# A change to a kernel

A Trainium2 kernel in raw Bass. Each change is traced through the code before it is run; then its result is given, and at the end why.

## The inputs

From the reference program:

~~~python
kernel_name = 'mk_seq_postln_d1_jaxref_r4_9fe9e4'
~~~

The reference program's inputs, by name, type and shape:

~~~text
L0_attn_X: float32 [8, 512, 256]
L0_attn_Wq: float32 [512, 256]
L0_attn_Wk: float32 [512, 256]
L0_attn_Wv: float32 [512, 256]
L0_attn_Wo: float32 [256, 512]
L0_attn_lq1: float32 [16, 16]
L0_attn_lk1: float32 [16, 16]
L0_attn_lq2: float32 [16, 16]
L0_attn_lk2: float32 [16, 16]
L0_attn_rms_scale: float32 [32]
L0_ffn_norm_gamma: float32 [256]
L0_ffn_slot_norm_gamma: float32 [256]
L0_ffn_slot_embeds: float32 [8, 128, 256]
L0_ffn_w1: float32 [8, 256, 1024]
L0_ffn_b1: float32 [8, 1024]
L0_ffn_w2: float32 [8, 1024, 256]
L0_ffn_b2: float32 [8, 256]
~~~

## The kernel

This version passes the check below. Parts that the changes do not touch are left out, as marked.

~~~python
import numpy as np
import concourse.bass as bass
from concourse import mybir
from contextlib import ExitStack
F32 = mybir.dt.float32
F32R = mybir.dt.float32r
ALU = mybir.AluOpType
ACT = mybir.ActivationFunctionType
AX = mybir.AxisListType
DBG = None
NB, N, D = 8, 512, 256
H, DH, DV = 16, 16, 32
E, S, HID = 8, 128, 1024
M = E * S
HD = H * DV
P = 128
NT, DC, HG = N // P, D // P, HD // P
STEPS = 2 * HG
HC = HID // P
LAMBDA_INIT = 0.8
EPS = 1e-5
NEG = -1e30
# ... lines 23 to 29 stand in the diff
    assert not any(queues.values()), queues
    return out
def phase1_schedules():
    def score(s):
        return [("A", s, u) for u in range(10)]
    def exponentials(s):
        return [("B", s, u) for u in range(5)]
    def values(s):
# ... lines 38 to 44 stand in the diff
        turn += woven(STEP_ORDER, {
            "p": values(s - 1), "B": exponentials(s), "a": score(s + 2) if s + 2 < STEPS else [],
            "T": [("T", s + 1, 0)], "S": [("SQ", s // 2 - 1, 0)] if s and s % 2 == 0 else []})
    last = STEPS - 1
# ... lines 49 to 60 stand in the diff
U_UNITS = [x for x in TURN if x[0] == "SL" or (x[0] in ("PVS", "PVV") and x[2] == NT - 1)]
NW, NS, NU = len(W_UNITS), len(S_UNITS), len(U_UNITS)
assert NW % 2 == 0 and NS % 2 == 0 and NU % 2 == 0
assert W_FIRST[-2:] == W_UNITS[-2:]
def w_reader(unit):
    return W_READER[unit[0]]
def u_reader(unit):
    return "act" if unit[0] == "SL" or unit[1] % 2 == 0 else "dve"
def read_by(units, reader, who, upto):
    return sum(reader(x) == who for x in units[:upto])
# ... lines 71 to 78 left out
def layer(nc, t, out, stop_after=3):
    ctx = ExitStack()
    with ctx:
# ... lines 82 to 84 left out
        def place(name, shape, dt, at):
            size = 4 * int(np.prod(shape[1:]))
            return nc.alloc_sbuf_tensor_at(name, shape, dt, offset=at), at + (size + 31) // 32 * 32
        def keep(name, shape, dt=F32):
            tensor, top[0] = place(name, shape, dt, top[0])
            return tensor
        ident = keep("ident", [P, P])
        powers = keep("powers", [P, 8])
        eps_col = keep("eps_col", [P, 1])
# ... lines 94 to 101 stand in the diff
        w_o = [keep(f"w_o{hl}", [P, HG, D], F32R) for hl in range(2)]
        sn_t = [keep(f"sn_t{hl}", [P, DC, M], F32R) for hl in range(2)]
        gamma = keep("gamma", [P, D])
        q_stack = keep("q_stack", [P, H, N], F32R)
        k_stack = keep("k_stack", [P, H, N], F32R)
        v_sb = keep("v_sb", [P, NT, HD])
        xn_t = [keep(f"xn_t{hl}", [P, DC, N], F32R) for hl in range(2)]
        x_raw = keep("x_raw", [P, DC, N])
        x_res = keep("x_res", [P, NT, D])
        m_col = keep("m_col", [P, STEPS, 16])
        m_row = keep("m_row", [16, 2, P], F32R)
        stat = keep("stat", [P, NT, 6])
# ... lines 114 to 120 stand in the diff
        x_t, stage, on, disp, e_c, xn = [], [], [], [], [], []
        for hl in range(2):
            tensor, at = place(f"x_t{hl}", [P, DC, N], F32R, at)
            x_t.append(tensor)
        for k in range(3):
            tensor, at = place(f"stage{k}", [P, 2, N], F32R, at)
            stage.append(tensor)
        for hl in range(2):
            tensor, at = place(f"on{hl}", [P, HG, N], F32R, at)
# ... lines 130 to 133 left out
            tensor, at = place(f"disp{hl}", [P, NT, M], F32R, at)
            disp.append(tensor)
        for k in range(2):
            tensor, at = place(f"e_c{k}", [P, M], F32, at)
            e_c.append(tensor)
        assert at <= top[0]
        r_at = top[0]
# ... lines 141 to 147 stand in the diff
            tensor, a3 = place(f"xn{hl}", [P, NT, D], F32R, a3)
            xn.append(tensor)
        ed_t, a3 = place("ed_t", [P, 4, N], F32, a3)
        assert max(a2, a3) <= nc.sbuf_usable_end, (max(a2, a3), nc.sbuf_usable_end)
        raw_at = p_at
        w_qk_raw, raw_at = place("w_qk_raw", [P, 2, DC, HD], F32, raw_at)
        w_v_raw, raw_at = place("w_v_raw", [P, DC, HD], F32, raw_at)
        w_o_raw, raw_at = place("w_o_raw", [P, HG, D], F32, raw_at)
        slot_raw, raw_at = place("slot_raw", [P, E, D], F32, raw_at)
        slot_n, raw_at = place("slot_n", [P, E, D], F32, raw_at)
        slot_gamma, raw_at = place("slot_gamma", [P, D], F32, raw_at)
        rms_col, raw_at = place("rms_col", [P, 1], F32, raw_at)
        lam_in, raw_at = place("lam_in", [P, 4, HG, DH], F32, raw_at)
# ... lines 161 to 164 left out
        qk_scr = nc.dram_tensor("qk_scr", [2, 2, HD, N], F32, **({"kind": DBG} if DBG else {})).ap()
# ... lines 166 to 170 left out
        def lo_part(eng, lo, src, hi):
            return eng.tensor_tensor(lo, src, hi.bitcast(F32), ALU.subtract)
# ... lines 173 to 181 left out
        with nc.Block() as block:
# ... lines 183 to 189 left out
            def _(dve):
                v = nc.vector
                n = [0]
                def link(ins):
                    n[0] += 1
                    ins.then_inc(pro_dve, 1)
                    dve.wait_ge(pro_dve, n[0])
# ... lines 197 to 223 left out
                for e in range(E):
                    ins = v.scalar_tensor_tensor(slot_n[:, e], slot_raw[:, e], small[:, 16 + e:17 + e],
# ... lines 226 to 233 left out
            def _(pool):
# ... lines 235 to 237 left out
                nc.gpsimd.memset(small[:, 40:48], 0.5).then_inc(pro_pool, 1)
# ... lines 239 to 243 left out
            def _(act):
                act.wait_ge(pro_dve, 4)
                nc.scalar.activation(lam_sum[:], lam_sum[:], ACT.Exp).then_inc(pro_act, 1)
                for k, (c, g) in enumerate(SN_UNITS):
                    act.wait_ge(pro_pe, k + 1)
                    nc.scalar.activation(sn_t[0][:, c, 512 * g:512 * g + 512], sn_bank(k), ACT.Copy)\
                        .then_inc(pro_act, 1)
            @block.tensor
            def _(pe):
                pe.wait_ge(pro_dve, slot_ready)
                for k, (c, g) in enumerate(SN_UNITS):
                    for e in range(4):
# ... lines 256 to 266 stand in the diff
        stage_out = [sem(f"stage_out{k}") for k in range(3)]
        m_row_in = [sem(f"m_row_in{k}") for k in range(2)]
        slots_out = [sem(f"slots_out{k}") for k in range(DC)]
        ec_out = [sem(f"ec_out{k}") for k in range(2)]
        STAGE_USES = [len(range(k, 8, 3)) for k in range(3)]
        stacks = (q_stack, k_stack)
        STACK_PARTS = ((0, 0, 1), (0, 1, 0))
        def ahead(i):
            return isinstance(i, int)
        def w_seq(i, kind, a, b=0):
            return (W_FIRST if ahead(i) else W_UNITS).index((kind, a, b))
        def s_seq(kind, a, b=0):
            return S_UNITS.index((kind, a, b))
        def u_seq(kind, a, b=NT - 1):
# ... lines 281 to 283 left out
        def w_unit(i, n):
            return w_bank(n if ahead(i) else n + len(W_FIRST))
# ... lines 286 to 289 left out
        def w_made(i, n):
            return w_ready, n + 1 if ahead(i) else len(W_FIRST) + i * NW + n + 1
# ... lines 292 to 298 left out
        def w_by_act(i, n):
            return w_by(i, n, "act", w_act, W_ACT)
        def w_reused(i, n):
            return n >= 2 or not ahead(i)
        def w_free(i, n):
            before = (W_FIRST if ahead(i) else W_UNITS)[n - 2]
            by = w_by_dve if w_reader(before) == "dve" else w_by_act
            return by(i, max(n - 1, 0))
        def u_by_dve(i, n):
            return u_dve, i * U_DVE + read_by(U_UNITS, u_reader, "dve", n) + START
        def u_by_act(i, n):
            return u_act, i * U_ACT + read_by(U_UNITS, u_reader, "act", n) + START
        def u_free(i, n):
            by = u_by_dve if u_reader(U_UNITS[n - 2]) == "dve" else u_by_act
            return by(i, max(n - 1, 0))
        def s_by_act(i, n):
# ... lines 315 to 320 stand in the diff
                mm = nc.tensor.matmul
                def products(out, pairs):
                    for k, (stationary, moving) in enumerate(pairs):
                        last = mm(out, stationary, moving, start=k == 0, stop=k == len(pairs) - 1)
                    return last
                def turn(i, schedule):
                    for kind, a, b in schedule:
                        if kind == "QK":
                            qk, hg = a // HG, a % HG
                            if a == 0:
                                pe.wait_ge(xt_split, 2 * (i + 1) + 2)
                            n = w_seq(i, kind, a)
                            if w_reused(i, n):
                                pe.wait_ge(*w_free(i, n))
                            products(w_unit(i, n), [
                                (w_qk[x][:, qk, c, P * hg:P * hg + P], x_t[y][:, c, :])
                                for c in range(DC) for x, y in PARTS]).then_inc(w_ready, 1)
                        elif kind == "VP":
                            n = w_seq(i, kind, a)
                            if w_reused(i, n):
                                pe.wait_ge(*w_free(i, n))
                            products(w_unit(i, n), [
                                (x_t[x][:, c, P * a:P * a + P], w_v[y][:, c, :])
# ... lines 344 to 350 stand in the diff
                            r, hg = 64 * (a % 2), a // 2
                            for h, qt, col in A_PIECES[b]:
                                keys = P * (qt + 1)
                                last = mm(w_unit(i, n)[:, col:col + keys],
                                          q_stack[r:r + 49, 4 * hg + h, P * qt:P * qt + P],
                                          k_stack[r:r + 49, 4 * hg + h, 0:keys], start=True, stop=True)
                            last.then_inc(w_ready, 1)
                        elif kind == "T":
                            n = w_seq(i, kind, a)
                            if w_reused(i, n):
                                pe.wait_ge(*w_free(i, n))
                            pe.wait_ge(*w_by_dve(i, 0 if a == 1 else w_seq(i, "A", a, 9) + 1))
                            nc.tensor.transpose(w_unit(i, n)[0:16, 0:P], m_col[:, a, :], ident[:])\
                                .then_inc(w_ready, 1)
                        elif kind == "B":
# ... lines 366 to 369 left out
                            r, hg = 64 * (a % 2), a // 2
# ... lines 371 to 378 left out
                            last.then_inc(s_ready, 1)
                        elif kind in ("PVS", "PVV"):
                            n = u_seq(kind, a, NT - 1)
                            if b == 0:
                                pe.wait_ge(masked, i * 5 * STEPS + 5 * (a + 1))
                                pe.wait_ge(*u_free(i, n))
                            hg = a // 2
                            for h in range(4):
                                unit, col = p_piece(h, b)
                                q0 = P * b
                                stationary = (ones[:] if kind == "PVS" else
                                              v_sb[:, b, DV * (4 * hg + h):DV * (4 * hg + h) + DV])
                                last = mm(u_bank(n)[DV * h:DV * h + DV, q0:N], stationary,
                                          p_sb[a % 2][:, unit, col:col + N - q0],
                                          start=b == 0, stop=b == NT - 1, skip_group_check=True)
                            if b == NT - 1:
                                last.then_inc(u_ready, 1)
                        elif kind == "MS":
# ... lines 397 to 421 stand in the diff
                            if w_reused(i, n):
                                pe.wait_ge(*w_free(i, n))
                            if a == 0:
                                pe.wait_ge(on_ready, i * HG + HG)
                            for k in range(2):
                                qt = 2 * a + k
                                last = products(w_unit(i, n)[:, D * k:D * k + D], [
                                    (on[x][:, hg, P * qt:P * qt + P], w_o[y][:, hg, :])
                                    for hg in range(HG) for x, y in PARTS])
                            last.then_inc(w_ready, 1)
                        elif kind == "XNT":
                            n = w_seq(i, kind, a)
                            if w_reused(i, n):
                                pe.wait_ge(*w_free(i, n))
                            pe.wait_ge(xn_ready, 2 * i + 1)
# ... lines 437 to 439 left out
                            last.then_inc(w_ready, 1)
                        elif kind == "L2":
                            n = s_seq(kind, a)
                            pe.wait_ge(*s_free(i, n))
                            if a == 0:
                                pe.wait_ge(*w_by_dve(i, w_seq(i, "XNT", 1) + 1))
# ... lines 446 to 450 left out
                            last.then_inc(s_ready, 1)
                        elif kind == "L1":
# ... lines 453 to 458 left out
                            last.then_inc(s_ready, 1)
                        elif kind == "TD":
                            n = w_seq(i, kind, a)
                            if w_reused(i, n):
                                pe.wait_ge(*w_free(i, n))
# ... lines 464 to 467 left out
                            last.then_inc(w_ready, 1)
                        elif kind == "SL":
                            n = u_seq(kind, a, b)
                            pe.wait_ge(*u_free(i, n))
                            if b == 0:
                                pe.wait_ge(*w_by_dve(i, w_seq(i, "TD", 4 * a + 3) + 1))
                            if (a, b) == (0, 0):
                                pe.wait_ge(xn_ready, 2 * i + 2)
                            products(u_bank(n), [
                                (xn[x][:, k, P * b:P * b + P], disp[y][:, k, 512 * a:512 * a + 512])
                                for k in range(NT) for x, y in PARTS]).then_inc(u_ready, 1)
# ... lines 479 to 482 left out
            def _(sp):
                def turn(i, schedule):
                    for kind, a, b in schedule:
                        if kind == "XL":
                            if not ahead(i):
                                sp.wait_ge(xt_split, 2 * (i + 1))
                                sp.nop(nofuse=True)
                            sp.dma_start(x_raw[:], t["x_t"][bass.ds(i + 1, 1)].rearrange(
                                "o (c p) n -> p (o c) n", p=P)).then_inc(xt_in, 16)
                            if not ahead(i):
                                sp.dma_start(x_res[:], t["x"][bass.ds(i, 1)].rearrange(
# ... lines 494 to 514 stand in the diff
                            r = 64 * (a % 2) + 49
                            sp.dma_start(q_stack[r:r + 1, 4 * (a // 2):4 * (a // 2) + 4, :].bitcast(F32)
                                         .rearrange("p h (k n) -> p (h k) n", n=P),
                                         m_row[:, a % 2, :].bitcast(F32)).then_inc(m_row_in[a % 2], 16)
                        elif kind == "XNT" and a == 0:
                            sp.wait_ge(x_ready, i + 1)
                            sp.nop(nofuse=True)
                            sp.dma_start(x_scr[bass.ds(i, 1)].rearrange("o p k d -> p (o k) d"), x_res[:])\
                                .then_inc(x_out, 16)
                        elif kind == "SL":
                            sp.wait_ge(*u_by_act(i, u_seq(kind, a, b) + 1))
                            sp.nop(nofuse=True)
# ... lines 527 to 537 left out
                    sp.wait_ge(xn_ready, 2 * i + 2)
# ... lines 539 to 542 left out
                    for k in range(2):
                        sp.wait_ge(ec_out[k], 32 * i + 32)
                        sp.nop(nofuse=True)
                    sp.wait_ge(x_out, 16 * i + 16)
                    sp.nop(nofuse=True)
                turn(-1, FIRST)
                with sp.Fori(0, NB) as i:
                    turn(i, TURN)
                sp.wait_ge(m_row_in[0], 64 * NB + 16)
            @block.scalar
            def _(act):
                ac = nc.scalar.activation
                def turn(i, schedule):
                    for kind, a, b in schedule:
# ... lines 557 to 567 stand in the diff
                        elif kind == "T":
                            act.wait_ge(*w_made(i, n))
                            ac(m_row[:, a % 2, :], w_unit(i, n)[0:16, 0:P], ACT.Copy).then_inc(w_act, 1)
                        elif kind == "B":
                            n = s_seq(kind, a, b)
                            if b == 0 and a >= 2:
                                act.wait_ge(u_ready, i * NU + 2 * (a - 1))
                            act.wait_ge(s_ready, i * NS + n + 1)
                            ac(p_sb[a % 2][:, b, :], s_unit(n).rearrange("p k n -> p (k n)"), ACT.Exp,
                               scale=float(DH) ** -0.5).then_inc(s_done, 1)
                        elif kind in ("PVS", "PVV") and a % 2 == 0 and b == NT - 1:
                            n = u_seq(kind, a)
                            if kind == "PVS":
                                act.wait_ge(o_squared, i * HG + a // 2 + START)
                            act.wait_ge(u_ready, i * NU + n + 1)
                            ac(o_tmp[:, 0 if kind == "PVS" else 1, :], u_bank(n), ACT.Copy)\
                                .then_inc(u_act, 1)
                        elif kind == "SQ":
                            act.wait_ge(o_ready, i * HG + a + 1)
                            ac(o_sq[:, a, :], o_sq[:, a, :], ACT.Square, scale=EPS ** 0.5)
# ... lines 588 to 597 stand in the diff
                        elif kind == "L2":
                            n = s_seq(kind, a)
                            act.wait_ge(gneg_ready, i * 4 + a + 1)
                            for k in range(2):
                                mt = 2 * a + k
                                if mt >= 4:
                                    act.wait_ge(w_ready, i * NW + w_seq(i, "TD", mt - 4) + 1)
                                last = ac(ed_t[:, mt % 4, :], s_unit(n)[:, k, :], ACT.Exp,
                                          bias=small[:, 16 + mt:17 + mt],
                                          accum_out=small[:, 24 + mt:25 + mt])
                            last.then_inc(s_done, 1)
                        elif kind == "L1":
# ... lines 610 to 613 left out
                            ac(e_c[a % 2][:], s_unit(n).rearrange("p k n -> p (k n)"), ACT.Exp,
                               bias=small[:, 44 + a:45 + a],
                               accum_out=small[:, 48 + a:49 + a]).then_inc(s_done, 1)
                        elif kind == "TD":
                            if a == 0:
                                for k in range(3):
                                    act.wait_ge(stage_out[k], 16 * (i + 2) * STAGE_USES[k])
                            act.wait_ge(*w_made(i, n))
                            ac(disp[0][:, :, P * a:P * a + P], w_unit(i, n).rearrange("p (k m) -> p k m", m=P),
                               ACT.Copy).then_inc(td_hi, 1)
                        elif kind == "SL":
# ... lines 625 to 627 left out
                            act.wait_ge(u_ready, i * NU + n + 1)
                            ac(slots[:, b, :], u_bank(n), ACT.Copy).then_inc(u_act, 1)
# ... lines 630 to 635 left out
            def _(pool):
                g = nc.gpsimd
                def turn(i, schedule):
                    for kind, a, b in schedule:
                        if kind == "B":
                            pool.wait_ge(*s_by_act(i, s_seq(kind, a, b) + 1))
# ... lines 642 to 653 left out
                        elif kind == "SQ":
                            pool.wait_ge(squares, i * HG + a + 1)
                            g.tensor_tensor(o_sq[:, a, :], o_sq[:, a, :], o_tmp[:, 1, :], ALU.add)\
                                .then_inc(o_squared, 1)
                        elif kind == "WO" and a == 1:
# ... lines 659 to 663 left out
                            g.tensor_tensor(small[:, 4:8], small[:, 0:4], powers[:, 0:4], ALU.pow)\
                                .then_inc(rstd_ready, 1)
                            pool.wait_ge(sq_ready, i + 1)
                            g.tensor_tensor(small[:, 56:60], sumsq[:], powers[:, 4:8], ALU.pow)\
                                .then_inc(norm_ready, 1)
# ... lines 669 to 673 left out
            def _(dve):
                v = nc.vector
                LINKS = 24
                def turn(i, schedule):
                    n_links = [0]
                    def link(ins):
                        n_links[0] += 1
                        ins.then_inc(chain_d, 1)
                        dve.wait_ge(chain_d, i * LINKS + n_links[0])
                    for kind, a, b in schedule:
                        if kind in W_READER:
                            n = w_seq(i, kind, a, b)
                        if kind == "XS":
                            if not ahead(i):
                                dve.wait_ge(u_ready, i * NU + u_seq("PVV", STEPS - 2) + 1)
                            dve.wait_ge(xt_in, 16 * (i + 1) + 16)
                            v.tensor_copy(x_t[0][:], x_raw[:]).then_inc(xt_split, 1)
# ... lines 691 to 698 stand in the diff
                            dve.nop(nofuse=True)
                            for h, qt, col in A_PIECES[b]:
                                keys = P * (qt + 1)
                                last = v.tensor_tensor_reduce(
                                    out=w_unit(i, n)[:, col:col + keys], in0=w_unit(i, n)[:, col:col + keys],
                                    in1=mask_a[:, N - keys:N], scale=1.0, scalar=-3e38, op0=ALU.add,
                                    op1=ALU.max, accum_out=m_col[:, a, 4 * h + qt:4 * h + qt + 1])
                            last.then_inc(w_dve, 1)
                        elif kind == "PVS" and a % 2 and b == NT - 1:
                            n = u_seq(kind, a)
                            dve.wait_ge(*u_by_act(i, n))
                            dve.wait_ge(u_ready, i * NU + n + 1)
                            v.tensor_tensor(o_sq[:, a // 2, :], o_tmp[:, 0, :], u_bank(n), ALU.mult)
                            v.tensor_tensor(o_tmp[:, 1, :], o_tmp[:, 1, :], u_bank(n), ALU.mult)\
                                .then_inc(u_dve, 1)
                        elif kind == "PVV" and a % 2 and b == NT - 1:
                            n, hg = u_seq(kind, a), a // 2
                            dve.wait_ge(*u_by_dve(i, n))
                            dve.wait_ge(u_ready, i * NU + n + 1)
                            v.scalar_tensor_tensor(o_tmp[:, 0, :], u_bank(n), neg_lam[:, hg:hg + 1],
                                                   o_tmp[:, 0, :], ALU.mult, ALU.mult).then_inc(u_dve, 1)
                            dve.wait_ge(*u_by_dve(i, n + 1))
                            v.tensor_tensor(o_sb[:, hg, :], o_tmp[:, 0, :], o_tmp[:, 1, :], ALU.add)\
# ... lines 722 to 728 stand in the diff
                                .then_inc(w_dve, 1)
                            dve.wait_ge(*w_by_dve(i, n + 1))
                            link(v.tensor_copy(on[0][:, a, :], o_sb[:, a, :]))
                            lo_part(v, on[1][:, a, :], o_sb[:, a, :], on[0][:, a, :]).then_inc(on_ready, 1)
                        elif kind == "WO":
                            if a == 0:
                                dve.wait_ge(xres_in, 16 * i + 16)
                            dve.wait_ge(*w_made(i, n))
                            x2 = x_res[:, 2 * a:2 * a + 2, :]
                            v.tensor_tensor(x2, x2, w_unit(i, n).rearrange("p (k d) -> p k d", d=D), ALU.add)\
                                .then_inc(w_dve, 1)
                            dve.wait_ge(*w_by_dve(i, n + 1))
                            for k in range(2 * a, 2 * a + 2):
                                last = v.bn_stats(stat[:, k, :], x_res[:, k, :])
                            if a == 1:
                                link(last)
                                dve.nop(nofuse=True)
# ... lines 746 to 774 stand in the diff
                        elif kind == "L2":
                            n = s_seq(kind, a)
                            dve.wait_ge(s_ready, i * NS + n + 1)
                            link(v.reduce_max(small[:, 8 + 2 * a:10 + 2 * a], s_unit(n), AX.X))
                            v.tensor_scalar(small[:, 16 + 2 * a:18 + 2 * a], small[:, 8 + 2 * a:10 + 2 * a],
                                            -1.0, None, ALU.mult).then_inc(gneg_ready, 1)
                            dve.wait_ge(*s_by_act(i, n + 1))
                            link(v.reciprocal(small[:, 32 + 2 * a:34 + 2 * a],
                                              small[:, 24 + 2 * a:26 + 2 * a]))
                            for mt in (2 * a, 2 * a + 1):
                                v.tensor_scalar(ed_t[:, mt % 4, :], ed_t[:, mt % 4, :],
                                                small[:, 32 + mt:33 + mt], None, ALU.mult)\
                                    .then_inc(ed_ready, 1)
                        elif kind == "L1":
                            n = s_seq(kind, a)
                            dve.wait_ge(s_ready, i * NS + n + 1)
                            link(v.reduce_max(small[:, 40 + a:41 + a],
                                              s_unit(n).rearrange("p k n -> p (k n)"), AX.X))
                            v.tensor_scalar(small[:, 44 + a:45 + a], small[:, 40 + a:41 + a],
                                            -1.0, None, ALU.mult).then_inc(cneg_ready, 1)
                            dve.wait_ge(*s_by_act(i, n + 1))
                            link(v.reciprocal(small[:, 52 + a:53 + a], small[:, 48 + a:49 + a]))
                            v.tensor_scalar(e_c[a % 2][:], e_c[a % 2][:], small[:, 52 + a:53 + a], None,
                                            ALU.mult).then_inc(ec_ready, 1)
                        elif kind == "TD":
                            hi, lo = (disp[hl][:, :, P * a:P * a + P] for hl in range(2))
                            dve.wait_ge(td_hi, i * E + a + 1)
                            lo_part(v, lo, w_unit(i, n).rearrange("p (k m) -> p k m", m=P), hi)\
                                .then_inc(w_dve, 1)
                    assert ahead(i) or n_links[0] == LINKS, n_links[0]
                dve.sem_inc(u_dve, START)
# ... lines 806 to 853 left out
        with nc.Block() as block:
# ... lines 855 to 878 left out
            def _(pool):
                for k in range(2):
                    pool.dma_start(start_scr[k], ident[0:16, 0:16]).then_inc(eo_out[k], 16 * START)
# ... lines 882 to 892 left out
            def _(pe):
                mm = nc.tensor.matmul
# ... lines 895 to 940 left out
            def _(dve):
                v = nc.vector
                def split_raw(expert, k, q):
# ... lines 944 to 947 left out
                    lo_part(v, parts[k][1][:], raw[:], parts[k][0][:]).then_inc(raw_split, 1)
                def turn(i, more):
                    for kind, k, hf, u in PAIR_ORDER:
# ... lines 951 to 953 left out
                        elif kind == "H":
# ... lines 955 to 960 left out
                            lo_part(v, lo, src, hi).then_inc(h_split, 1)
# ... lines 962 to 1017 left out
        with nc.Block() as block:
# ... lines 1019 to 1061 left out
            def _(pe):
                mm = nc.tensor.matmul
# ... lines 1064 to 1087 left out
            def _(act):
                def work(batch, k, pair, order):
                    for kind, ahead_by, u in order:
                        b, kb, pb = batch + 1, 1 - k, pair + k
                        if kind == "ES":
                            act.wait_ge(eo_loaded[kb], 16 * pb + 16)
                            nc.scalar.activation(eo_p[kb][0][:], eo_in[kb][:], ACT.Copy).then_inc(eo_hi, 1)
# ... lines 1095 to 1100 left out
            def _(dve):
# ... lines 1102 to 1104 left out
                def work(batch, k, pair, order):
                    for kind, ahead_by, u in order:
                        b, kb, pb = batch + 1, 1 - k, pair + k
                        if kind == "ES":
                            dve.wait_ge(eo_hi, b + 1)
                            lo_part(v, eo_p[kb][1][:], eo_in[kb][:], eo_p[kb][0][:]).then_inc(eo_split, 1)
# ... lines 1111 to 1114 left out
                        elif kind == "Y":
# ... lines 1116 to 1119 left out
                            v.tensor_tensor(x, x, u_bank(u)[:, 0:D], ALU.add).then_inc(y_done, 1)
# ... lines 1121 to 1137 left out
def layouts(L0_attn_X, L0_attn_Wq, L0_attn_Wk, L0_attn_Wv, L0_attn_Wo, L0_attn_lq1, L0_attn_lk1,
# ... lines 1139 to 1143 left out
        return np.repeat(x.reshape(HG, 4, DH).transpose(1, 0, 2), DV, axis=0)
    rows = np.arange(P)
    arrays = {
        "x": L0_attn_X,
        "x_t": L0_attn_X.transpose(0, 2, 1)[list(range(NB)) + [0]],
        "w_qk": np.stack([tiled(L0_attn_Wq.T), tiled(L0_attn_Wk.T)], axis=1),
        "w_v": tiled(L0_attn_Wv.T), "w_o": tiled(L0_attn_Wo.T),
        "lam_in": np.stack([per_head(x) for x in (L0_attn_lq1, L0_attn_lq2, L0_attn_lk1, L0_attn_lk2)], 1),
        "rms_col": np.tile(L0_attn_rms_scale, 4)[:, None],
        "gamma": np.broadcast_to(L0_ffn_norm_gamma, (P, D)),
        "slot_gamma": np.broadcast_to(L0_ffn_slot_norm_gamma, (P, D)),
        "slot": L0_ffn_slot_embeds.transpose(1, 0, 2),
        "w1": L0_ffn_w1, "w2": L0_ffn_w2,
# ... lines 1157 to 1164 stand in the diff
    return {k: np.ascontiguousarray(v) for k, v in arrays.items()}
def kernel(**inputs):
    import concourse.bacc as bacc
    from concourse.bass_utils import run_bass_kernel_spmd
    nc = bacc.Bacc("TRN2", target_bir_lowering=False, num_devices=1)
    arrays = layouts(**{k: np.asarray(v) for k, v in inputs.items()})
    t = {k: nc.dram_tensor("in_" + k, v.shape, F32, kind="ExternalInput").ap() for k, v in arrays.items()}
    out = nc.dram_tensor("out", (NB, N, D), F32, kind="ExternalOutput").ap()
# ... lines 1173 to 1175 left out
~~~

## The check

Each version is built for the chip and then run in the instruction-level simulator with its race detector on. The run must end, and the outputs must be finite and agree with the reference within bounds. A version can fail by a data race, a semaphore race, a deadlock, NaN or inf, wrong values, a read of memory that it has not written, or a refusal by the build. The simulator fills memory that was never written with NaN and refuses most reads of bytes that still belong to an earlier tile.

## Change 1, to the kernel above

~~~diff
--- before.py
+++ after.py
@@ -23,7 +23,8 @@
 START = 1
 PARTS = ((0, 0), (0, 1), (1, 0))
 STEP_ORDER = "aBaBaapaBBTapBaSapapaapppp"
-LAST_ORDER = "pppppppBpXqqBqBBBppppppppqSqmqmmqmqmmvvwwvxx21v2DD2DD2fffDfsfDff1sf1DfffDfffffsfff1sfffff"
+LAST_ORDER = "pppppppBpXqqBqBBBppppppppqSqmqmqqmmmvmwwnvfffnfvfnxxf21v2DD2DD2fffDfsfDff1sf1DfffDfffffsfff1sfffff"
+QK_ORDER = [k for hg in range(HG) for k in (hg, HG + hg)]
 def woven(order, queues):
     queues = {letter: list(units) for letter, units in queues.items()}
     out = [queues[letter].pop(0) for letter in order if queues[letter]]
@@ -38,7 +39,7 @@
         return [(kind, s, j) for kind in ("PVS", "PVV") for j in range(NT)] if s >= 0 else []
     def units(kind, count):
         return [(kind, k, 0) for k in range(count)]
-    x_split, projections, v_units = [("XS", 0, 0)], units("QK", 2 * HG), units("VP", NT)
+    x_split, projections, v_units = [("XS", 0, 0)], [("QK", k, 0) for k in QK_ORDER], units("VP", NT)
     first = [("XL", 0, 0)] + x_split + projections + v_units + score(0) + score(1) + [("T", 0, 0)]
     turn = [("XL", 0, 0)]
     for s in range(STEPS - 1):
@@ -49,12 +50,12 @@
     turn += woven(LAST_ORDER, {
         "p": values(last - 1) + values(last), "B": exponentials(last), "S": [("SQ", HG - 1, 0)],
         "X": x_split, "q": projections, "v": v_units, "f": score(0) + score(1),
-        "m": units("MS", 1) + units("MT", 1) + units("MB", HG), "w": units("WO", 2),
+        "m": units("MS", 2) + units("MB", HG), "n": units("LN", 3), "w": units("WO", 2),
         "x": units("XNT", DC), "2": units("L2", 4), "1": units("L1", NT), "D": units("TD", E),
         "s": [("SL", a, b) for a in range(2) for b in range(DC)]})
     return first, turn + [("T", 0, 0)]
 FIRST, TURN = phase1_schedules()
-W_READER = {"QK": "dve", "VP": "act", "A": "dve", "T": "act", "MS": "act", "MT": "act", "MB": "dve",
+W_READER = {"QK": "dve", "VP": "act", "A": "dve", "T": "act", "MS": "act", "MB": "dve",
             "WO": "dve", "XNT": "dve", "TD": "dve"}
 W_FIRST, W_UNITS = ([x for x in units if x[0] in W_READER] for units in (FIRST, TURN))
 S_UNITS = [x for x in TURN if x[0] in ("B", "L2", "L1")]
@@ -94,8 +95,8 @@
         base = top[0]
         ones = keep("ones", [P, DV])
         mask_a = keep("mask_a", [P, N])
-        head_mean = keep("head_mean", [P, 4])
-        head_rows = keep("head_rows", [16, HG, P])
+        head_mean = keep("head_mean", [P, DV])
+        head_rows = keep("head_rows", [P, P])
         neg_lam = keep("neg_lam", [P, HG])
         w_qk = [keep(f"w_qk{hl}", [P, 2, DC, HD], F32R) for hl in range(2)]
         w_v = [keep(f"w_v{hl}", [P, DC, HD], F32R) for hl in range(2)]
@@ -114,7 +115,6 @@
         aggr = keep("aggr", [P, NT, 2])
         small = keep("small", [P, 64])
         sumsq = keep("sumsq", [P, NT])
-        r_rms = keep("r_rms", [P, NT * H])
         p_at = top[0]
         p_sb = [keep(f"p_sb{k}", [P, 5, 1024]) for k in range(2)]
         at = p_at
@@ -141,7 +141,6 @@
         o_sb, a2 = place("o_sb", [P, HG, N], F32, r_at)
         o_tmp, a2 = place("o_tmp", [P, 2, N], F32, a2)
         o_sq, a2 = place("o_sq", [P, HG, N], F32, a2)
-        r_row = nc.alloc_sbuf_tensor_at("r_row", [16, N], F32, offset=r_at + 4 * HG * N)
         xn_f, a3 = place("xn_f", [P, NT, D], F32, r_at)
         slots = nc.alloc_sbuf_tensor_at("slots", [P, DC, 512], F32, offset=r_at)
         for hl in range(2):
@@ -256,11 +255,11 @@
                         last = nc.tensor.transpose(sn_bank(k)[:, P * e:P * e + P],
                                                    slot_n[:, 4 * g + e, P * c:P * c + P], ident[:])
                     last.then_inc(pro_pe, 1)
-        (w_ready, w_dve, w_act, s_ready, s_done, u_ready, u_dve, u_act, xt_in, xt_split, qk_hi, stack_in,
+        (w_ready, w_dve, w_act, s_ready, s_done, u_ready, u_dve, u_act, xt_in, xt_split, qk_hi, stack_first, stack_rest,
          xres_in, masked, o_ready, squares, o_squared, r_ready, on_ready, stats_ready, rstd_ready, x_ready,
          sq_ready, norm_ready, xn_ready, xnt_hi, gneg_ready, ed_ready, td_hi, cneg_ready,
          ec_ready, x_out, chain_d, chain_p) = (sem(x) for x in (
-             "w_ready w_dve w_act s_ready s_done u_ready u_dve u_act xt_in xt_split qk_hi stack_in "
+             "w_ready w_dve w_act s_ready s_done u_ready u_dve u_act xt_in xt_split qk_hi stack_first stack_rest "
              "xres_in masked o_ready squares o_squared r_ready on_ready stats_ready rstd_ready x_ready "
              "sq_ready norm_ready xn_ready xnt_hi gneg_ready ed_ready td_hi cneg_ready "
              "ec_ready x_out chain_d chain_p").split())
@@ -315,6 +314,7 @@
             return s_done, i * NS + n + START
         def s_free(i, n):
             return s_by_act(i, max(n - 1, 0))
+        r_rms = o_tmp[:, 0, :]
         with nc.Block() as block:
             @block.tensor
             def _(pe):
@@ -344,7 +344,9 @@
                                 for c in range(DC) for x, y in PARTS]).then_inc(w_ready, 1)
                         elif kind == "A":
                             if (a, b) == (0, 0):
-                                pe.wait_ge(stack_in, 192 * (i + 1) + 192)
+                                pe.wait_ge(stack_first, 192 * (i + 1) + 192)
+                            if (a, b) == (2, 0):
+                                pe.wait_ge(stack_rest, 192 * i + 192)
                             n = w_seq(i, kind, a, b)
                             if w_reused(i, n):
                                 pe.wait_ge(*w_free(i, n))
@@ -397,25 +399,17 @@
                             n = w_seq(i, kind, a)
                             pe.wait_ge(*w_free(i, n))
                             pe.wait_ge(o_squared, i * HG + HG + START)
-                            for k in range(NT):
-                                for hg in range(HG):
-                                    col = H * k + 4 * hg
-                                    last = mm(w_unit(i, n)[:, col:col + 4], o_sq[:, hg, P * k:P * k + P],
-                                              head_mean[:], start=True, stop=True)
-                            last.then_inc(w_ready, 1)
-                        elif kind == "MT":
-                            n = w_seq(i, kind, a)
-                            pe.wait_ge(*w_free(i, n))
-                            pe.wait_ge(r_ready, i + 1)
-                            for k in range(NT):
-                                last = nc.tensor.transpose(w_unit(i, n)[0:H, P * k:P * k + P],
-                                                           r_rms[:, H * k:H * k + H], ident[:])
+                            for hg in range(HG):
+                                last = mm(w_unit(i, n)[DV * hg:DV * hg + DV, 0:N // 2], head_mean[:],
+                                          o_sq[:, hg, N // 2 * a:N // 2 * a + N // 2],
+                                          start=True, stop=True, skip_group_check=True)
                             last.then_inc(w_ready, 1)
                         elif kind == "MB":
                             n = w_seq(i, kind, a)
                             pe.wait_ge(*w_free(i, n))
-                            pe.wait_ge(*w_by_act(i, w_seq(i, "MT", 0) + 1))
-                            mm(w_unit(i, n), head_rows[:, a, :], r_row[:], start=True, stop=True)\
+                            pe.wait_ge(r_ready, 2 * i + 2)
+                            rows = slice(DV * a, DV * a + DV)
+                            mm(w_unit(i, n), head_rows[rows, :], r_rms[rows, :], start=True, stop=True)\
                                 .then_inc(w_ready, 1)
                         elif kind == "WO":
                             n = w_seq(i, kind, a)
@@ -494,21 +488,25 @@
                                     "o (k p) d -> p (o k) d", p=P)).then_inc(xres_in, 16)
                         elif kind == "QK":
                             sp.wait_ge(*w_by_dve(i, w_seq(i, kind, a) + 1))
-                            qk, hg = a // HG, a % HG
+                            qk, hg, pos = a // HG, a % HG, QK_ORDER.index(a)
                             sp.dma_start(qk_scr[qk, :, P * hg:P * hg + P, :].rearrange("l p n -> p l n"),
-                                         stage[a % 3][:].bitcast(F32)).then_inc(stage_out[a % 3], 16)
-                            if a % HG == HG - 1:
-                                for k in range(3):
+                                         stage[pos % 3][:].bitcast(F32)).then_inc(stage_out[pos % 3], 16)
+                            if pos in (1, 7):
+                                for k in range(min(3, pos + 1)):
                                     sp.wait_ge(stage_out[k], 16 * ((i + 1) * STAGE_USES[k]
-                                                                   + len(range(k, a + 1, 3))))
+                                                                   + len(range(k, pos + 1, 3))))
                                 if not ahead(i):
-                                    sp.wait_ge(s_ready, i * NS + s_seq("B", STEPS - 1, 4) + 1)
-                                view = qk_scr[qk].rearrange("l (h m r) n -> l m r h n", m=2, r=DH)
-                                for m in range(2):
-                                    for k, part in enumerate(STACK_PARTS[qk]):
-                                        r = 64 * m + DH * k
-                                        sp.dma_start(stacks[qk][r:r + DH, :, :].bitcast(F32),
-                                                     view[part, m]).then_inc(stack_in, 16)
+                                    sp.wait_ge(s_ready, i * NS + s_seq("B", 1 if pos == 1 else 7, 4) + 1)
+                                    sp.nop(nofuse=True)
+                                loaded, g0, g1 = (stack_first, 0, 1) if pos == 1 else (stack_rest, 1, HG)
+                                for q in range(2):
+                                    view = qk_scr[q].rearrange("l (h m r) n -> l m r h n", m=2, r=DH)
+                                    for m in range(2):
+                                        for k, part in enumerate(STACK_PARTS[q]):
+                                            r = 64 * m + DH * k
+                                            sp.dma_start(
+                                                stacks[q][r:r + DH, 4 * g0:4 * g1, :].bitcast(F32),
+                                                view[part, m, :, 4 * g0:4 * g1]).then_inc(loaded, 16)
                         elif kind == "T":
                             n = w_seq(i, kind, a)
                             sp.wait_ge(*w_by_act(i, n + 1))
@@ -557,11 +555,12 @@
                         if kind in W_READER:
                             n = w_seq(i, kind, a, b)
                         if kind == "QK":
-                            if a >= 3:
-                                act.wait_ge(stage_out[a % 3],
-                                            16 * ((i + 1) * STAGE_USES[a % 3] + a // 3))
+                            pos = QK_ORDER.index(a)
+                            if pos >= 3:
+                                act.wait_ge(stage_out[pos % 3],
+                                            16 * ((i + 1) * STAGE_USES[pos % 3] + pos // 3))
                             act.wait_ge(*w_made(i, n))
-                            ac(stage[a % 3][:, 0, :], w_unit(i, n), ACT.Copy).then_inc(qk_hi, 1)
+                            ac(stage[pos % 3][:, 0, :], w_unit(i, n), ACT.Copy).then_inc(qk_hi, 1)
                         elif kind == "VP":
                             act.wait_ge(*w_made(i, n))
                             ac(v_sb[:, a, :], w_unit(i, n), ACT.Copy).then_inc(w_act, 1)
@@ -588,10 +587,8 @@
                             ac(o_tmp[:, 1, :], o_sb[:, a, :], ACT.Square).then_inc(squares, 1)
                         elif kind == "MS":
                             act.wait_ge(*w_made(i, n))
-                            ac(r_rms[:], w_unit(i, n)[:, 0:NT * H], ACT.Sqrt).then_inc(w_act, 1)
-                        elif kind == "MT":
-                            act.wait_ge(*w_made(i, n))
-                            ac(r_row[:], w_unit(i, n)[0:H, :], ACT.Copy).then_inc(w_act, 1)
+                            ac(r_rms[:, N // 2 * a:N // 2 * a + N // 2], w_unit(i, n)[:, 0:N // 2],
+                               ACT.Sqrt).then_inc(w_act, 1)
                         elif kind == "XNT":
                             act.wait_ge(*w_made(i, n))
                             ac(xn_t[0][:, a, :], w_unit(i, n), ACT.Copy).then_inc(xnt_hi, 1)
@@ -691,8 +688,9 @@
                             dve.wait_ge(xt_split, 2 * (i + 1) + 1)
                             lo_part(v, x_t[1][:], x_raw[:], x_t[0][:]).then_inc(xt_split, 1)
                         elif kind == "QK":
-                            dve.wait_ge(qk_hi, 8 * (i + 1) + a + 1)
-                            lo_part(v, stage[a % 3][:, 1, :], w_unit(i, n), stage[a % 3][:, 0, :])\
+                            pos = QK_ORDER.index(a)
+                            dve.wait_ge(qk_hi, 8 * (i + 1) + pos + 1)
+                            lo_part(v, stage[pos % 3][:, 1, :], w_unit(i, n), stage[pos % 3][:, 0, :])\
                                 .then_inc(w_dve, 1)
                         elif kind == "A":
                             dve.wait_ge(*w_made(i, n))
@@ -722,7 +720,8 @@
                                 .then_inc(o_ready, 1)
                         elif kind == "MS":
                             dve.wait_ge(*w_by_act(i, n + 1))
-                            v.reciprocal(r_rms[:], r_rms[:]).then_inc(r_ready, 1)
+                            half = r_rms[:, N // 2 * a:N // 2 * a + N // 2]
+                            v.reciprocal(half, half).then_inc(r_ready, 1)
                         elif kind == "MB":
                             dve.wait_ge(*w_made(i, n))
                             v.tensor_tensor(o_sb[:, a, :], o_sb[:, a, :], w_unit(i, n), ALU.mult)\
@@ -746,29 +745,32 @@
                                 for k in range(NT):
                                     last = v.bn_aggr(aggr[:, k, :], stat[:, k, :])
                                 last.then_inc(stats_ready, 1)
-                                dve.wait_ge(rstd_ready, i + 1)
-                                for k in range(NT):
-                                    last = v.tensor_scalar(x_res[:, k, :], x_res[:, k, :], aggr[:, k, 0:1],
-                                                           small[:, 4 + k:5 + k], ALU.subtract, ALU.mult)
-                                last.then_inc(x_ready, 1)
-                                dve.wait_ge(x_ready, i + 1)
-                                for k in range(NT):
-                                    last = v.tensor_tensor_reduce(
-                                        out=xn_f[:, k, :], in0=x_res[:, k, :], in1=x_res[:, k, :], scale=1.0,
-                                        scalar=0.0, op0=ALU.mult, op1=ALU.add, accum_out=sumsq[:, k:k + 1])
-                                last.then_inc(sq_ready, 1)
-                                dve.wait_ge(norm_ready, i + 1)
-                                link(v.tensor_scalar(small[:, 56:60], small[:, 56:60], 1e-12,
-                                                     float(D) ** -0.5, ALU.max, ALU.mult))
-                                link(v.reciprocal(small[:, 0:4], small[:, 56:60]))
-                                for k in range(NT):
-                                    last = v.scalar_tensor_tensor(xn_f[:, k, :], x_res[:, k, :],
-                                                                  small[:, k:k + 1], gamma[:],
-                                                                  ALU.mult, ALU.mult)
-                                last.then_inc(xn_ready, 1)
-                                dve.wait_ge(xn_ready, 2 * i + 1)
-                                link(v.tensor_copy(xn[0][:], xn_f[:]))
-                                lo_part(v, xn[1][:], xn_f[:], xn[0][:]).then_inc(xn_ready, 1)
+                        elif kind == "LN" and a == 0:
+                            dve.wait_ge(rstd_ready, i + 1)
+                            for k in range(NT):
+                                last = v.tensor_scalar(x_res[:, k, :], x_res[:, k, :], aggr[:, k, 0:1],
+                                                       small[:, 4 + k:5 + k], ALU.subtract, ALU.mult)
+                            last.then_inc(x_ready, 1)
+                            dve.wait_ge(x_ready, i + 1)
+                            for k in range(NT):
+                                last = v.tensor_tensor_reduce(
+                                    out=xn_f[:, k, :], in0=x_res[:, k, :], in1=x_res[:, k, :], scale=1.0,
+                                    scalar=0.0, op0=ALU.mult, op1=ALU.add, accum_out=sumsq[:, k:k + 1])
+                            last.then_inc(sq_ready, 1)
+                        elif kind == "LN" and a == 1:
+                            dve.wait_ge(norm_ready, i + 1)
+                            link(v.tensor_scalar(small[:, 56:60], small[:, 56:60], 1e-12,
+                                                 float(D) ** -0.5, ALU.max, ALU.mult))
+                            link(v.reciprocal(small[:, 0:4], small[:, 56:60]))
+                            for k in range(NT):
+                                last = v.scalar_tensor_tensor(xn_f[:, k, :], x_res[:, k, :],
+                                                              small[:, k:k + 1], gamma[:],
+                                                              ALU.mult, ALU.mult)
+                            last.then_inc(xn_ready, 1)
+                        elif kind == "LN":
+                            dve.wait_ge(xn_ready, 2 * i + 1)
+                            link(v.tensor_copy(xn[0][:], xn_f[:]))
+                            lo_part(v, xn[1][:], xn_f[:], xn[0][:]).then_inc(xn_ready, 1)
                         elif kind == "XNT":
                             dve.wait_ge(xnt_hi, 2 * i + a + 1)
                             lo_part(v, xn_t[1][:, a, :], w_unit(i, n), xn_t[0][:, a, :]).then_inc(w_dve, 1)
@@ -1157,8 +1159,9 @@
         "b1": L0_ffn_b1.reshape(E, HC, P).transpose(0, 2, 1),
         "b2": np.broadcast_to(L0_ffn_b2[:, None, :], (E, P, D)),
         "ident": np.eye(P, dtype=np.float32),
-        "head_mean": np.kron(np.eye(4), np.full((DV, 1), 1 / DV)).astype(np.float32),
-        "head_rows": np.kron(np.eye(H), np.ones((1, DV))).reshape(H, HG, P).astype(np.float32),
+        "head_mean": np.kron(np.eye(4), np.full((DV, DV // 4), 1 / DV)).astype(np.float32),
+        "head_rows": np.tile(np.kron(np.eye(4), np.eye(DV // 4, 1) @ np.ones((1, DV))), (HG, 1))
+        .astype(np.float32),
         "mask_a": np.concatenate([np.zeros((P, N - P)), np.where(rows[None] > rows[:, None], NEG, 0.0)],
                                  axis=1).astype(np.float32),
     }
~~~

### Trace

1. Hunks in order.
 - `LAST_ORDER` is rewoven and `QK_ORDER` added. MT goes, MS becomes two units, and LN is new.
 - `W_READER` loses MT. `head_mean` becomes [P,32] and `head_rows` [P,P].
 - The `r_rms` and `r_row` buffers go. `r_rms` is now `o_tmp[:, 0, :]`.
 - `stack_in` splits into `stack_first` and `stack_rest`.
 - PE: the A waits, MS and MB. SP: QK staging by `pos` and two partial stack loads.
 - ACT: QK and MS. DVE: QK, MS, and LN split out of WO. Host arrays change.

2. Does `assert not any(queues.values())` hold?
 - Letters: p 7+1+8=16, B 5, X 1, q 3+5=8, S 1, m 6 (2 MS + 4 MB), v 4, w 2, n 3, x 2, D 8, s 4.
 - Digits: 2 appears 4 times, 1 appears 4 times.
 - f appears 30 times for 20 units. `if queues[letter]` skips the surplus, and every queue empties.

3. Do the bank asserts hold?
 - W units before had MS+MT+4 MB = 6 and now have 2+4 = 6, so NW is unchanged. LN is not in `W_READER`.
 - The 20th f lies in the `fffff` after the eighth D. After it only s and 1 remain, so the last two W units are A(1,9) and T(0,0), the same as in FIRST.

4. Stage slots.
 - `QK_ORDER` = [0,4,1,5,2,6,3,7]. PE's `if a == 0` xt_split wait is still on the first QK.
 - ACT at pos 3 waits `16*((i+1)*3+1)` on stage_out[0]. At pos 5 it waits `16*((i+1)*2+1)` on slot 2, and at pos 7 it waits `+2` on slot 1.
 - Each count equals the DMAs already issued from that slot, and the next one cannot be issued before this wait, so no other increment can fill it.
 - DVE waits `8*(i+1)+pos+1`, matching the order in which ACT increments.

5. Stack loads.
 - At pos 1 SP waits for one more DMA each on slots 0 and 1, that is q and k of hg 0. At pos 7 the counts are 3, 3 and 2.
 - Heads 0:4 occupy scratch rows 0..127, exactly the hg 0 block. Shapes are [16,4,512] on both sides.
 - Each load has 2·2·3 = 12 DMAs, so 192. FIRST gives 192 to both semaphores.
 - `stack_first` at A(0,0): 192 for i=-1. In turn 0 it is 384, fed by that turn's pos 1. In turn 7 it is 1728.
 - `stack_rest` at A(2,0): 192 in turn 0, and 192·(i+1) in turn i, fed by the preceding pos 7. In turn 7 it is 1536. All counts match.

6. Can the early load overwrite stack bytes in use? Heads 0:4 serve steps 0 and 1 (hg=a//2). SP waits for `s_seq("B", 1, 4) + 1` on s_ready, and this turn's A(0) and A(1) ran in the previous turn. The Trainium skill's TensorE page says matmuls complete in program order, so that increment covers them. Heads 4:16 wait for B(7,4). The m row at r+49 lies outside the 48 loaded rows.

7. Can qk_scr be rewritten while a load still reads it? The next turn's pos 0 store follows DVE's QK, which follows PE's QK. By then PE has passed A(0,0) of the earlier turn (first load) and A(2,0) of the current turn (rest load). Both waits demand full DMA completion.

8. Removing `stack_in` removed a hidden guard.
 - Stage lies in p_sb[0]: x_t fills 8192 B and stage 12288 B, 20480 in all. Formerly A(0,0) implied that every stage DMA was done.
 - Now `stack_first` covers only pos 0 and 1. Can B(0,0) of turn 0 overwrite stages still being read?
 - `STEP_ORDER` begins "aB", so PE meets A(2,0), with `pe.wait_ge(stack_rest, 192 * i + 192)`, before B(0,0). SP issued those loads only after all stage_out waits.
 - ACT's exponential needs B's s_ready, so the chain holds. In the loop, TD's own stage_out waits remain.

9. MS arithmetic and legality.
 - `head_mean` is kron(eye4, 32×8) = [128,32]. The output is 32 rows at partitions 0/32/64/96 by 256 columns, and row j holds the mean of head j//8.
 - The four starts are in different quadrants, so none clears another's bits. The PSUM page of the Trainium skill gives the cleared zone as bank × written quadrants.
 - ACT reads columns 0:256 on 128 partitions, all written. Two MS units fill 512 columns.

10. MB.
 - `head_rows` is kron(eye4, 8×32) = [32,128], tiled to [128,128]. Rows 32a..32a+31 select row 8·(m//32) of r_rms, hence the head of output partition m.
 - Both operands start at partition 32a, with K=32, a permitted row-tile start. The output is 128×512 fp32, one bank.
 - Could different row tiles hit one bank at once? MB0 and MB1 take alternate banks. MB2 waits `w_free` for DVE's read of MB0, so the writes do not overlap.
 - `r_ready` rises twice a turn, and 2i+2 covers both halves.

11. r_rms aliasing.
 - o_tmp[:,0] was last read by DVE's add into o_sb(3), which increments o_ready. ACT SQ, Pool SQ (`o_squared`), PE MS and ACT MS follow in that chain.
 - xn[1] sits at r_at+8192, the same bytes. DVE writes it in LN 2, after waiting `w_made` for all four MBs, so PE's reads are finished.
 - ed_t covers o_sq. ACT writes it in L2, after MS 0 and 1 were made.

12. LN split.
 - Pool's WO branch waits stats_ready, then sq_ready. DVE reaches LN 0 right after WO 1 ("wwn"), so Pool is fed.
 - LN 1 waits norm_ready. The A units between need PE, which needs stack_first and w_free, neither depending on the LN unit that follows.
 - XNT on PE waits xn_ready 2i+1, and LN 1 and 2 precede it ("fnxx"). SL's 2i+2 also comes later.
 - Links are 1 in WO and 3 in LN as before, so 24 holds. The A units do not touch small, aggr, xn_f or x_res.

13. Moved A and VP.
 - The first v follows all p, so v_sb is free. The last v precedes the first D, so disp does not cover x_t early.
 - m_col columns 0 and 1 were transposed earlier in the turn or before it.
 - on remains ahead of WO. e_c[0], which overlaps on[1], comes after WO.

14. Space shrinks: head_mean +96 B, head_rows −1536 B, r_rms −256 B. The loads of the two constants stand in omitted lines. One semaphore is added, and the total is not printed.

15. No fault follows from the printed lines. The riskiest new access is B(0) over the stage buffers, closed by the `stack_rest` wait at A(2,0). The version is expected to pass.

Verdict before the run: it passes the check (chance of passing: 87 in 100).

### Result

The version passed the check.

## Why change 1 passed

A near version deadlocked:

~~~text
DeadlockException: Deadlock detected!
simulate(): machine quiescent with 7 timeline(s) still parked — deadlock:
  Core 0: ACT waits for PE, PE waits for ACT.
  The program has branches, so an instruction said to be still to come may never run.
  Core 0: ACT is stuck at I-2539 (Activation, kernel.py:591): w_ready (Sem105) is 107 and must be >= 108. PE I-397 (Matmult, kernel.py:356) adds 1 on each pass of its loop, and PE is stuck in that loop at I-1391; 117 more instructions would add to it.
[cut]
~~~

From that version to this one:

~~~diff
--- before.py
+++ after.py
@@ -315,5 +315,5 @@
         def s_free(i, n):
             return s_by_act(i, max(n - 1, 0))
-        r_rms = o_sq[:, 0, :]
+        r_rms = o_tmp[:, 0, :]
         with nc.Block() as block:
             @block.tensor
@@ -498,4 +498,5 @@
                                 if not ahead(i):
                                     sp.wait_ge(s_ready, i * NS + s_seq("B", 1 if pos == 1 else 7, 4) + 1)
+                                    sp.nop(nofuse=True)
                                 loaded, g0, g1 = (stack_first, 0, 1) if pos == 1 else (stack_rest, 1, HG)
                                 for q in range(2):
@@ -587,6 +588,4 @@
                         elif kind == "MS":
                             act.wait_ge(*w_made(i, n))
-                            if a == 0:
-                                act.wait_ge(*w_made(i, w_seq(i, kind, 1)))
                             ac(r_rms[:, N // 2 * a:N // 2 * a + N // 2], w_unit(i, n)[:, 0:N // 2],
                                ACT.Sqrt).then_inc(w_act, 1)
~~~

The weakest place is where the square-rooted means go. ACT writes half 0 of `r_rms` after the first MS unit, while PE's second MS unit still has `o_sq` to read. With `r_rms = o_sq[:, 0, :]` that write goes into the tensor that MS 1 reads, though into columns 0:256, while MS 1 reads columns 256:512, so the bytes do not overlap. The near version nevertheless made ACT wait, at `a == 0`, for `w_made` of MS 1.

That wait closes a cycle through two W banks. The order is MS 0, QK at `pos` 5, MS 1. MS 1 takes MS 0's bank, so `w_free` waits for MS 0's reader, which `W_READER` gives as ACT. ACT was parked before that very read.

The count agrees. `W_FIRST` has 33 units, and in turn 0 MS 1 is preceded by 60 A, 7 T, 6 QK and MS 0, which is 74. Its `w_ready` value is 33 + 74 + 1 = 108. The message shows 107 and needs 108, with "ACT waits for PE, PE waits for ACT".

Removing that wait removes the cycle. `r_rms = o_tmp[:, 0, :]` also moves the write off `o_sq` altogether, so ACT plainly needs no wait for MS 1. The last readers of those bytes precede `o_ready`, and MS waits for `o_squared`, which follows. `xn[1]` reuses them only after DVE has passed all four MB `w_made` waits. The deciding rule, that a unit reuses the bank of two units back, comes from the code.

On a chip. No chip run of this version is shown, and a pass in the simulator leaves that open.

The trace in hindsight. The forecast was right. Step 11 decided it: it follows `o_tmp[:, 0]` from its last reader through `o_squared` to `xn[1]`. No step follows `w_free` from MS 1 back to ACT's read of MS 0, the cycle of the near version. Step 8's stage guard and step 12's split LN order are consistent with the pass. In step 13 the overlaps of `disp` with `x_t` and of `e_c[0]` with `on[1]` rest on left-out placement lines, and step 14 forms no total.

To carry over. When one unit is split into two that share alternating PSUM banks, check that the reader of the first half never waits, before that very read, for a later unit that needs that reader's bank back, and check that its output does not cover an operand which the second half still reads.
